# A change to a kernel

A Trainium2 kernel in raw Bass. Each change is traced through the code before it is run; then its result is given, and at the end why.

## The inputs

From the reference program:

~~~python
kernel_name = 'mk_decoder_preln_d2_seqx_r4_6f22cf'
~~~

The reference program's inputs, by name, type and shape:

~~~text
x: float32 [2, 512, 512]
ctx_2048: float32 [2, 1024, 512]
L0_attn_W_in: float32 [2048, 512]
L0_attn_conv_w: float32 [1024, 1024]
L0_attn_W_x: float32 [160, 1024]
L0_attn_W_dt: float32 [1024, 128]
L0_attn_b_dt: float32 [1024]
L0_attn_D: float32 [1024]
L0_attn_W_out: float32 [512, 1024]
L0_xattn_wq: float32 [512, 512]
L0_xattn_bq: float32 [512]
L0_xattn_wkv: float32 [1024, 512]
L0_xattn_bkv: float32 [1024]
L0_xattn_wp: float32 [512, 512]
L0_xattn_bp: float32 [512]
L0_ffn_sw1: float32 [256, 512]
L0_ffn_swg: float32 [256, 512]
L0_ffn_sw2: float32 [512, 256]
L0_ffn_rw1: float32 [16, 256, 128]
L0_ffn_rwg: float32 [16, 256, 128]
L0_ffn_rw2: float32 [16, 128, 256]
L0_ffn_Wg: float32 [16, 512]
L0_ffn_Wdown: float32 [128, 512]
L0_ffn_Wup: float32 [512, 128]
L0_ffn_biases: float32 [16]
L1_attn_qkv_w: float32 [6144, 512]
L1_attn_out_w: float32 [512, 2048]
L1_attn_gate_w: float32 [2048, 512]
L1_attn_norm_w: float32 [2048]
L1_xattn_Wq: float32 [512, 512]
L1_xattn_Wg: float32 [512, 512]
L1_xattn_bg: float32 [512]
L1_xattn_Wkv: float32 [1024, 512]
L1_xattn_Wo: float32 [512, 512]
L1_ffn_gate_w: float32 [2048, 512]
L1_ffn_up_w: float32 [2048, 512]
L1_ffn_down_w: float32 [512, 2048]
~~~

## The kernel

This version passes the check below. Parts that the changes do not touch are left out, as marked.

~~~python
import numpy as np
import concourse.bass as bass
from concourse import mybir
F32 = mybir.dt.float32
BF16 = mybir.dt.bfloat16
U32 = mybir.dt.uint32
F32R = mybir.dt.float32r
ALU = mybir.AluOpType
ACT = mybir.ActivationFunctionType
AX = mybir.AxisListType
P = 128
TOK, DM = 1024, 512
TT, KD = TOK // P, DM // P
BANK = 512
CTX = 2048
CHUNK = 2 * P
# ... lines 17 to 29 left out
        self.xF = self.at("xF", [P, KD, TOK], F32, 16)
# ... lines 31 to 39 left out
        self.ps = nc.alloc_psum_tensor("ps", [P, 8, BANK], F32)
        self.f_rows = nc.dram_tensor("f_rows", (len(FJOBS), P, KD, BANK), F32, kind="Internal").ap()
    def at(self, name, shape, dt, kb):
        off = self.base + int(kb * 1024)
        return self.nc.alloc_sbuf_tensor_at(name, shape, dt, offset=off)
    def sem(self, name):
        s = self.nc.alloc_semaphore(name)
        self.stage_sems.append(s)
        return s
# ... lines 49 to 141 left out
def turn_and_split(c, tag, high, low, norm=None):
    nc = c.nc
    turned, high_done, low_done = c.sem(f"{tag}_turned"), c.sem(f"{tag}_high_done"), c.sem(f"{tag}_low_done")
    def tile_of(part, t):
        return part[:, :, t * P:(t + 1) * P]
    with nc.Block() as block:
        if norm:
            @block.gpsimd
            def _(pool):
                rstd_pool(c, norm[0], norm[1])
        @block.vector
        def _(dve):
            if norm:
                layernorm_dve(c, tag, *norm)
            for t in range(TT):
                dve.wait_ge(high_done, t + 1)
                nc.vector.tensor_tensor(tile_of(low, t), c.ps[:, t, :].rearrange("p (k t) -> p k t", k=KD),
                                        tile_of(high, t).bitcast(F32), ALU.subtract).then_inc(low_done, 1)
            dve.wait_ge(low_done, TT)
        @block.scalar
        def _(act):
            for t in range(TT):
                act.wait_ge(turned, t + 1)
                nc.scalar.activation(tile_of(high, t), c.ps[:, t, :].rearrange("p (k t) -> p k t", k=KD),
                                     ACT.Copy).then_inc(high_done, 1)
        @block.tensor
        def _(pe):
            for t in range(TT):
                if norm:
                    pe.wait_ge(norm[2], t + 1)
                for k in range(KD):
                    last = nc.tensor.transpose(c.ps[:, t, k * P:(k + 1) * P], c.xn[:, t, k * P:(k + 1) * P], c.ident[:])
                last.then_inc(turned, 1)
def product_of_parts(nc, out, lhsT, rhs, start, stop):
    nc.tensor.matmul(out, lhsT[0], rhs[0], start=start, stop=False)
    nc.tensor.matmul(out, lhsT[0], rhs[1], start=False, stop=False)
    return nc.tensor.matmul(out, lhsT[1], rhs[0], start=False, stop=stop)
def turn_normed(c, tag):
    nc = c.nc
    turned = c.sem(f"{tag}_turned")
    moved_act, moved_dve = c.sem(f"{tag}_moved_act"), c.sem(f"{tag}_moved_dve")
    with nc.Block() as block:
        @block.vector
        def _(dve):
            for t in range(1, TT, 2):
                dve.wait_ge(turned, t + 1)
                nc.vector.tensor_copy(c.xF[:, :, t * P:(t + 1) * P],
                                      c.ps[:, t, :].rearrange("p (k t) -> p k t", k=KD)).then_inc(moved_dve, 1)
        @block.scalar
        def _(act):
            for t in range(0, TT, 2):
                act.wait_ge(turned, t + 1)
                nc.scalar.activation(c.xF[:, :, t * P:(t + 1) * P],
                                     c.ps[:, t, :].rearrange("p (k t) -> p k t", k=KD), ACT.Copy).then_inc(moved_act, 1)
        @block.tensor
        def _(pe):
            for t in range(TT):
                for k in range(KD):
                    last = nc.tensor.transpose(c.ps[:, t, k * P:(k + 1) * P], c.xn[:, t, k * P:(k + 1) * P], c.ident[:])
                last.then_inc(turned, 1)
def mixer(c):
# ... lines 203 to 206 left out
    def parts(name, shape, high_at, low_at):
# ... lines 208 to 220 left out
    x_parts = parts("x", [P, KD, TOK], 16, 188)
# ... lines 222 to 230 left out
    SPLITS = [(in_x[0], winx[:, rows(0)], [w[:, rows(0)] for w in winx_parts]),
# ... lines 232 to 295 left out
    with nc.Block() as block:
# ... lines 297 to 300 left out
        def _(pe):
            for j, (n, m) in enumerate(JOBS):
                tok = slice(n * BANK, (n + 1) * BANK)
# ... lines 304 to 398 left out
        last = nc.vector.tensor_scalar(ints[:, j, :], src[:, j, :], -ROUND, None, ALU.add)
    return last
def cross_attention(c):
    nc = c.nc
    H, DH, KEYS = 16, 32, 1024
    KT = KEYS // P
# ... lines 405 to 409 left out
    wqT = c.at("b_wqT", [P, KD, DM], BF16, 123)
# ... lines 411 to 424 left out
    qF = c.at("b_qF", [P, KD, TOK], F32, 16)
# ... lines 426 to 446 left out
    NC = CTX // CHUNK
    in_k, in_v, in_wq, in_b = c.sem("b_in_k"), c.sem("b_in_v"), c.sem("b_in_wq"), c.sem("b_in_b")
    in_ctx = [c.sem(f"b_in_ctx{slot}") for slot in range(2)]
    w_high, w_low, ctx_high, ctx_low = (c.sem(f"b_{n}") for n in ("w_high", "w_low", "ctx_high", "ctx_low"))
    k_done, k_moved, v_done, v_moved = (c.sem(f"b_{n}") for n in ("k_done", "k_moved", "v_done", "v_moved"))
    normed, aggr_done, rstd_done = c.sem("b_normed"), c.sem("b_aggr_done"), c.sem("b_rstd_done")
    with nc.Block() as block:
        @block.sync
        def _(sp):
# ... lines 456 to 467 left out
            sp.wait_ge(w_low, 2)
# ... lines 469 to 473 left out
        def _(pe):
            for n in range(NC):
                pe.wait_ge(w_low, 1)
# ... lines 477 to 485 left out
                pe.wait_ge(w_low, 2)
# ... lines 487 to 495 left out
        def _(act):
            def high_context(n):
# ... lines 498 to 500 left out
                nc.scalar.activation(ctx_parts[0][:, n % 2], ctxT[:, n % 2], ACT.Copy).then_inc(ctx_high, 1)
            act.wait_ge(in_k, 16)
            nc.scalar.activation(wk_parts[0][:], wkT[:], ACT.Copy).then_inc(w_high, 1)
            high_context(0)
            act.wait_ge(in_v, 16)
            nc.scalar.activation(wv_parts[0][:], wvT[:], ACT.Copy).then_inc(w_high, 1)
# ... lines 507 to 519 left out
        def _(dve):
            def low_weights(i, raw, parts):
                dve.wait_ge(w_high, i + 1)
                nc.vector.tensor_tensor(parts[1][:], raw[:], parts[0][:].bitcast(F32), ALU.subtract).then_inc(w_low, 1)
            def low_context(n):
                dve.wait_ge(ctx_high, n + 1)
                nc.vector.tensor_tensor(ctx_parts[1][:, n % 2], ctxT[:, n % 2], ctx_parts[0][:, n % 2].bitcast(F32),
                                        ALU.subtract).then_inc(ctx_low, 1)
# ... lines 528 to 553 left out
    SOURCES = ([(wq_int, wqT, m) for m in range(KD)] + [(wp_int, wpT, m) for m in range(KD)]
               + [(xq, xqF, t) for t in range(TT)])
    def turn_target(j):
        _, dst, m = SOURCES[j]
# ... lines 558 to 560 left out
    with nc.Block() as block:
# ... lines 562 to 580 left out
        def _(act):
            for j in range(0, len(SOURCES), 2):
                act.wait_ge(turned, j + 1)
                nc.scalar.activation(turn_target(j), turned_bank(j), ACT.Copy).then_inc(turned_act, 1)
# ... lines 585 to 587 left out
            nc.scalar.activation(swp_row[:], c.ps[:, 6, :], ACT.Copy).then_inc(spread_moved, 1)
# ... lines 589 to 595 left out
    with nc.Block() as block:
# ... lines 597 to 617 left out
        def _(act):
            act.wait_ge(scales_ready, 2)
            for j in range(2 * KD):
                n, m = j // KD, j % KD
                act.wait_ge(q_scaled, j + 1)
                nc.scalar.activation(qF[:, m, n * BANK:(n + 1) * BANK], q_raw[:, j % 2, :], ACT.Identity,
                                     bias=bq[:, m:m + 1]).then_inc(q_ready, 1)
    GROUPS = [(b, f) for b in range(2) for f in range(KD)]
    NG, QT = len(GROUPS), BANK // P
    UNITS = 4 * QT
    PAIRS = 2 * NG
    TILES, NT = 4 * KT, 4 * KT * NG
    TURNS_PER = 2 * KT // 4
    NSS = PAIRS * TURNS_PER
# ... lines 632 to 636 left out
    job_done, job_read = c.sem("b_job_done"), c.sem("b_job_read")
    nm_split, ones_set, vones_set = (c.sem(f"b_{n}") for n in ("nm_split", "ones_set", "vones_set"))
# ... lines 639 to 645 stand in the diff
        g, here = slot // SLOTS, len(JOBS)
        JOBS += [("max", gg, u) for gg in range(1, NG) for u in range(UNITS) if max(0, SLOTS * (gg - 1) - LEAD + u) == slot]
        q = (slot - 3) // (2 * TURNS_PER) - 1
        if slot == 2 * (TURNS_PER * (q + 1) + 1) + 1 and 0 <= q < PAIRS:
            JOBS.append(("pair", q, 0))
        if g + 1 < NG and slot % SLOTS == TURN_AT:
# ... lines 652 to 656 left out
    with nc.Block() as block:
        @block.gpsimd
        def _(pool):
            def split_group(g, part):
                b, f = GROUPS[g]
                k, q = KF[:, f, b * KEYS:(b + 1) * KEYS], qF[:, f, b * BANK:(b + 1) * BANK]
                if part == 0:
                    for h in range(4):
                        pool.wait_ge(in_st[(g - 1) % 2][h], 96 * ((g - 1) // 2 + 1))
                src, parts = ((k, k_parts), (q, q_parts))[part % 2]
                if part < 2:
                    nc.gpsimd.tensor_copy(parts[:, 0, :], src).then_inc(split_done, 1)
                else:
                    pool.wait_ge(split_done, 2 + 4 * (g - 1) + part - 1)
                    nc.gpsimd.tensor_tensor(parts[:, 1, :], src, parts[:, 0, :].bitcast(F32), ALU.subtract).then_inc(split_done, 1)
# ... lines 672 to 691 left out
        def _(sp):
            def stack(g, h):
# ... lines 694 to 696 left out
                if g >= 2:
                    sp.wait_ge(st_done, TILES * (g - 2) + 2 * KT * (h // 2 + 1))
                for place, part in enumerate((0, 0, 1)):
                    sp.dma_start(kS[place * DH:(place + 1) * DH, s_, h, :].bitcast(F32),
                                 k_parts[rows, part, :].bitcast(F32)).then_inc(in_st[s_][h], 16)
                for place, part in enumerate((0, 1, 0)):
                    sp.dma_start(qS[place * DH:(place + 1) * DH, s_, h, :].bitcast(F32),
                                 q_parts[rows, part, :].bitcast(F32)).then_inc(in_st[s_][h], 16)
            def maxima(g):
                s_ = g % 2
                sp.wait_ge(nm_split, 2 * (g + 1))
                for part in range(2):
                    for h in range(4):
                        sp.dma_start(qS[96 + part:97 + part, s_, h, :].bitcast(F32),
                                     nm_parts[h * QT:(h + 1) * QT, s_, part, :].bitcast(F32)).then_inc(in_rows[s_], 16)
# ... lines 712 to 779 left out
        def _(act):
            (b, f) = GROUPS[0]
            nc.scalar.activation(k_parts[:, 0, :], KF[:, f, b * KEYS:(b + 1) * KEYS], ACT.Copy).then_inc(split_done, 1)
            nc.scalar.activation(q_parts[:, 0, :], qF[:, f, b * BANK:(b + 1) * BANK], ACT.Copy).then_inc(split_done, 1)
            def move_result(q):
                act.wait_ge(av_done, KT * (q + 1))
                if q >= 1:
                    act.wait_ge(job_done, JOBS.index(("pair", q - 1, 0)) + 1)
                nc.scalar.activation(oT[:], c.ps[:, 7, :], ACT.Copy).then_inc(o_moved, 1)
# ... lines 789 to 797 left out
        def _(dve):
            def job(j):
# ... lines 800 to 805 left out
                elif kind == "turn":
# ... lines 807 to 811 left out
                    nc.vector.tensor_tensor(nm_parts[:, g % 2, 1, :], turned, nm_parts[:, g % 2, 0, :].bitcast(F32),
                                            ALU.subtract).then_inc(nm_split, 1)
# ... lines 814 to 827 left out
            nc.vector.tensor_tensor(k_parts[:, 1, :], KF[:, f, b * KEYS:(b + 1) * KEYS], k_parts[:, 0, :].bitcast(F32),
                                    ALU.subtract).then_inc(split_low, 1)
            dve.wait_ge(split_done, 2)
            nc.vector.tensor_tensor(q_parts[:, 1, :], qF[:, f, b * BANK:(b + 1) * BANK], q_parts[:, 0, :].bitcast(F32),
                                    ALU.subtract).then_inc(split_low, 1)
# ... lines 833 to 841 left out
    with nc.Block() as block:
# ... lines 843 to 863 left out
        def _(act):
            for t in range(TT):
                act.wait_ge(oturned, t + 1)
                nc.scalar.activation(oqF[:, :, t * P:(t + 1) * P], obank(t), ACT.Copy).then_inc(oturned_moved, 1)
# ... lines 868 to 880 left out
def experts(c):
    nc = c.nc
    E, LAT, HID, SCALE = 16, 128, 256, 2.5
# ... lines 884 to 889 left out
    wgT = c.at("c_wgT", [P, KD, E], F32, 68)
# ... lines 891 to 927 left out
    HALF = E // 2
    SPLITS = [(loaded, w[:, h * HALF:(h + 1) * HALF], [p_[:, h * HALF:(h + 1) * HALF] for p_ in parts])
              for loaded, w, parts in ((in_r1, r1T, r1_parts), (in_rg, rgT, rg_parts)) for h in range(2)]
    with nc.Block() as block:
# ... lines 932 to 956 left out
        def _(act):
            act.wait_ge(logit_done, 1)
            nc.scalar.activation(prob[:].rearrange("p t e -> p (t e)"), c.ps[:, 6, 0:TT * E], ACT.Sigmoid).then_inc(prob_done, 1)
            for n in range(2):
                act.wait_ge(lat_done, n + 1)
                nc.scalar.activation(xl_parts[0][:, n * BANK:(n + 1) * BANK], c.ps[:, 4 + n, :], ACT.Copy).then_inc(lat_moved, 1)
            for j, (n, m) in enumerate(JOBS):
                loaded, src, dst = SPLITS[j]
                act.wait_ge(loaded, 16)
                nc.scalar.activation(dst[0], src, ACT.Copy).then_inc(r_high, 1)
# ... lines 967 to 973 left out
        def _(dve):
# ... lines 975 to 993 left out
            for n in range(2):
                dve.wait_ge(lat_moved, n + 1)
                tok = slice(n * BANK, (n + 1) * BANK)
                nc.vector.tensor_tensor(xl_parts[1][:, tok], c.ps[:, 4 + n, :], xl_parts[0][:, tok].bitcast(F32),
                                        ALU.subtract).then_inc(lat_low, 1)
            for j, (n, m) in enumerate(JOBS):
                _, src, dst = SPLITS[j]
                dve.wait_ge(r_high, j + 1)
                nc.vector.tensor_tensor(dst[1], src, dst[0].bitcast(F32), ALU.subtract).then_inc(r_low, 1)
# ... lines 1003 to 1010 left out
    with nc.Block() as block:
        @block.tensor
        def _(pe):
            pe.wait_ge(lat_low, 2)
            pe.wait_ge(r_low, len(SPLITS))
# ... lines 1016 to 1088 left out
def linear_attention(c):
    nc = c.nc
    H, D = 32, 64
    PAIRS, GP = H // 2, 4
    G, CH = PAIRS // GP, TT // 2
    F = H * D
    at = 52.0
# ... lines 1096 to 1109 left out
    x_parts = [c.at("d_x_high", [P, KD, TOK], F32R, 16), take("x_low", [P, KD, TOK], F32R, 16)]
    v = take("v", [P, TT, DM], F32, 16)
    qF = take("qF", [P, TOK], F32, 4)
    qD = take("qD", [P, TOK], F32, 4)
    kF = take("kF", [P, TOK], F32, 4)
# ... lines 1115 to 1118 left out
    S = take("S", [P, CH - 1, 2, P], F32, 3)
# ... lines 1120 to 1130 left out
    bdec = c.at("d_bdec", [P, PAIRS], F32, 50.75)
    nw = c.at("d_nw", [P, PAIRS], F32, 51)
# ... lines 1133 to 1136 left out
    in_p, w_high, w_low = ([c.sem(f"d_{n}_{i}") for i in "qkg"] for n in ("in_p", "w_high", "w_low"))
# ... lines 1138 to 1141 left out
    proj_done, proj_moved = c.sem("d_proj_done"), c.sem("d_proj_moved")
# ... lines 1143 to 1149 left out
    c_splits = [(in_cw, 16, ctx.wkT[:], [w[:] for w in ctx.wk_parts]),
                (in_cx, 16, ctx.ctxT[:, 0], [x[:, 0] for x in ctx.ctx_parts]),
                (in_cw, 32, ctx.wvT[:], [w[:] for w in ctx.wv_parts]),
# ... lines 1153 to 1158 stand in the diff
        return 4 * min(SG * (i + 1) + 1, PAIRS) + TT * i
    def pair_weights(sp, p):
        for i, name in enumerate(("d_wq", "d_wk", "d_wg")):
            if p >= 1:
                sp.wait_ge(w_low[i], p)
# ... lines 1164 to 1188 left out
    with nc.Block() as block:
        @block.sync
        def _(sp):
# ... lines 1192 to 1194 left out
            for p in range(PAIRS):
# ... lines 1196 to 1212 left out
                if p % GP == 0:
                    g = p // GP
                    if g >= 1:
                        sp.wait_ge(proj_done, first_job(GP * (g - 1)) + 6 + TT)
# ... lines 1217 to 1221 left out
            sp.wait_ge(proj_done, first_job(PAIRS - GP) + 6 + TT)
            sp.dma_start(ctx.wkT[:], tiled(c.dram["e_wkT"])).then_inc(in_cw, 16)
            output_weights(sp, SUMS - 1)
            sp.wait_ge(proj_done, first_job(PAIRS - 1) + 4)
            sp.wait_ge(w_low[2], PAIRS)
# ... lines 1227 to 1239 left out
        def _(pe):
# ... lines 1241 to 1260 left out
                                 stop=True).then_inc(out_done, 1)
# ... lines 1262 to 1268 stand in the diff
                                            [x[:, k, n * BANK:(n + 1) * BANK] for x in x_parts], k == 0, k == KD - 1)
# ... lines 1270 to 1280 stand in the diff
                for t in range(TT):
                    j = first_job(GP * g) + 6 + t
                    pe.wait_ge(proj_moved, j - 1)
                    for k in range(KD):
                        last = product_of_parts(nc, c.ps[:, j % 2, :], [x[:, k, t * P:(t + 1) * P] for x in x_parts],
                                                [w[:, k, :] for w in wv_parts], k == 0, k == KD - 1)
                    last.then_inc(proj_done, 1)
            def products(p, b):
                if b == 0:
                    pe.wait_ge(proj_moved, first_job(p) + 4)
# ... lines 1291 to 1293 left out
                for ch in range(CH):
                    tok = slice((b * CH + ch) * P, (b * CH + ch + 1) * P)
                    for hh in range(2):
                        rows = slice(hh * D, (hh + 1) * D)
                        last = nc.tensor.matmul(c.ps[:, 2 + (j + hh) % 2, ch * P:(ch + 1) * P], kF[rows, tok], qF[rows, tok],
# ... lines 1299 to 1309 left out
            def updates(p):
                pe.wait_ge(t_moved, 2 * (p + 1))
                if p % GP == 0:
                    pe.wait_ge(proj_moved, first_job(p) + 6 + TT)
# ... lines 1314 to 1364 left out
            gates(0)
            values(0)
            for p in range(PAIRS):
                products(p, 0)
                turn_keys(p)
                if p + 1 < PAIRS:
                    queries_keys(p + 1, 0, 1)
                products(p, 1)
                if p + 1 < PAIRS:
# ... lines 1374 to 1376 left out
                if p + 1 < PAIRS:
                    queries_keys(p + 1, 2, 4)
# ... lines 1379 to 1386 stand in the diff
            sum_outputs(SUMS - 1)
        @block.scalar
        def _(act):
            def pair(p, first=0, last=6):
# ... lines 1391 to 1397 stand in the diff
                        act.wait_ge(qd_done, 2 * p)
                    if i == 2 and p >= 1:
                        act.wait_ge(t_done, 2 * p)
# ... lines 1401 to 1407 stand in the diff
                    if i % 2 == 1 and p + 1 < PAIRS:
                        high_weights(p + 1, i // 2)
            def values(g):
                j = first_job(GP * g) + 6
                if g >= 1:
                    act.wait_ge(o_done, 2 * GP * g)
                for t in range(TT):
                    act.wait_ge(proj_done, j + t + 1)
                    nc.scalar.activation(v[:, t, :], c.ps[:, (j + t) % 2, :], ACT.Silu).then_inc(proj_moved, 1)
# ... lines 1417 to 1421 left out
            def high_gated(p, b):
                tok = slice(b * BANK, (b + 1) * BANK)
# ... lines 1424 to 1426 left out
                nc.scalar.activation(ga_parts[0][:, p % SG, tok], ga[:, p % 2, tok], ACT.Copy).then_inc(ga_high, 1)
            def high_outputs(i):
# ... lines 1429 to 1431 left out
                nc.scalar.activation(wo_parts[0][:], wo[:], ACT.Copy).then_inc(wo_high, 1)
            def high_weights(p, i):
                act.wait_ge(in_p[i], 16 * (p + 1))
                if p >= 1:
                    act.wait_ge(w_low[i], p)
                nc.scalar.activation(w3_parts[0][:, i], w3[:, i], ACT.Copy).then_inc(w_high[i], 1)
            def high_values(g):
# ... lines 1439 to 1441 left out
                nc.scalar.activation(wv_parts[0][:], wv[:], ACT.Copy).then_inc(wv_high, 1)
            for n in range(2):
                act.wait_ge(acc_turned, n + 1)
                nc.scalar.activation(accF[:, n * BANK:(n + 1) * BANK], c.ps[:, n, :], ACT.Copy).then_inc(acc_moved, 1)
            for i in range(3):
                high_weights(0, i)
            for t in range(TT):
                act.wait_ge(x_turned, t + 1)
                nc.scalar.activation(tile_of(x_parts[0], t), x_bank(t), ACT.Copy).then_inc(x_high, 1)
            high_values(0)
            pair(0)
            values(0)
            for p in range(PAIRS):
# ... lines 1455 to 1464 stand in the diff
                        high_gated(p, b)
                if p + 1 < PAIRS:
                    for b in range(2):
                        high_gated(p, b)
                if p % SG == SG - 1 and p + 1 < PAIRS:
                    high_outputs(p // SG)
                if p % GP == GP - 2 and p + 2 < PAIRS:
                    high_values(p // GP + 1)
                if p + 1 < PAIRS and (p + 1) % GP == 0:
                    values((p + 1) // GP)
            for i, (loaded, count, raw, parts) in enumerate(c_splits):
# ... lines 1476 to 1479 left out
                nc.scalar.activation(parts[0], raw, ACT.Copy).then_inc(c_high, 1)
        @block.gpsimd
        def _(pool):
# ... lines 1483 to 1486 left out
            for p in range(PAIRS):
                pool.wait_ge(in_g[p % 3], 32 * (p // 3 + 1))
# ... lines 1489 to 1495 stand in the diff
                                            qdec[:, p % 3, :].unsqueeze(1).to_broadcast([P, CH, P]),
                                            ALU.mult).then_inc(qd_done, 1)
                for b in range(2):
# ... lines 1499 to 1501 left out
                    tok = slice(b * BANK, (b + 1) * BANK)
                    nc.gpsimd.tensor_tensor(sqsum[:, tok], sqsum[:, tok], sq[:, b, :], ALU.add).then_inc(sqsum_done, 1)
        @block.vector
        def _(dve):
# ... lines 1506 to 1532 left out
            def round_weights(parts):
                for _ in range(parts):
                    (weight_scales, weight_round)[weight_part[0] % 2](weight_part[0] // 2)
                    weight_part[0] += 1
# ... lines 1537 to 1574 left out
            def gate(p, b):
                tok = slice(b * BANK, (b + 1) * BANK)
                dve.wait_ge(sq_done, 2 * p + b + 1)
                nc.vector.scalar_tensor_tensor(ga[:, p % 2, tok], c.ps[:, 6 + b, :], nw[:, p:p + 1],
                                               ga[:, p % 2, tok], ALU.mult, ALU.mult).then_inc(ga_done, 1)
            def low_gated(p, b):
                tok = slice(b * BANK, (b + 1) * BANK)
                dve.wait_ge(ga_high, 2 * p + b + 1)
                nc.vector.tensor_tensor(ga_parts[1][:, p % SG, tok], ga[:, p % 2, tok],
                                        ga_parts[0][:, p % SG, tok].bitcast(F32), ALU.subtract).then_inc(ga_low, 1)
            def low_outputs(i):
                dve.wait_ge(wo_high, i + 1)
                nc.vector.tensor_tensor(wo_parts[1][:], wo[:], wo_parts[0][:].bitcast(F32), ALU.subtract).then_inc(wo_low, 1)
            def context_low(i):
                loaded, count, raw, parts = c_splits[i]
                dve.wait_ge(c_high, i + 1)
# ... lines 1591 to 1597 stand in the diff
                    if g == 0:
                        nc.vector.tensor_copy(y[:, t, :], c.ps[:, 2 + j % 2, :]).then_inc(a_moved, 1)
                    else:
                        nc.vector.tensor_tensor(y[:, t, :], c.ps[:, 2 + j % 2, :], y[:, t, :], ALU.add).then_inc(a_moved, 1)
            def low_weights(p, i):
                if p < PAIRS:
                    dve.wait_ge(w_high[i], p + 1)
                    nc.vector.tensor_tensor(w3_parts[1][:, i], w3[:, i], w3_parts[0][:, i].bitcast(F32),
                                            ALU.subtract).then_inc(w_low[i], 1)
            def low_values(g):
                dve.wait_ge(wv_high, g + 1)
                nc.vector.tensor_tensor(wv_parts[1][:], wv[:], wv_parts[0][:].bitcast(F32), ALU.subtract).then_inc(wv_low, 1)
            def low_x(t):
                dve.wait_ge(x_high, t + 1)
                nc.vector.tensor_tensor(tile_of(x_parts[1], t), x_bank(t), tile_of(x_parts[0], t).bitcast(F32),
                                        ALU.subtract).then_inc(x_low, 1)
# ... lines 1614 to 1627 left out
            round_weights(2)
# ... lines 1629 to 1631 left out
            round_weights(2 * UNITS_FIRST - 2)
            for p in range(PAIRS):
                mask_products(p, 0)
# ... lines 1635 to 1652 stand in the diff
                    low_values(p // GP + 1)
                if p + 1 < PAIRS:
                    round_weights(1)
                low_weights(p + 2, 2)
                for b in range(2):
                    gate(p, b)
                    if p == PAIRS - 1:
                        low_gated(p, b)
                if p % GP == GP - 1 and p + 1 < PAIRS:
# ... lines 1662 to 1667 stand in the diff
        self.wqT = c.at("e_wqT", [P, KD, DM], F32, 52)
        self.wgT = c.at("e_wgT", [P, KD, DM], F32, 60)
# ... lines 1670 to 1675 left out
        self.qF = c.at("e_qF", [P, KD, TOK], F32, 116)
        self.z = c.at("e_z", [P, 2 * KD, BANK], F32, 132)
        self.v = c.at("e_v", [P, self.ST, KD, self.W], F32, 146.5)
# ... lines 1679 to 1684 stand in the diff
    W = P + 1
    NC, TILES = CTX // CHUNK, CHUNK // P
# ... lines 1687 to 1689 left out
    kf, v, ex, blocks, bg = g.kf, g.v, g.ex, g.blocks, g.bg
    in_w, in_b = c.sem("e_in_w"), c.sem("e_in_b")
# ... lines 1692 to 1697 stand in the diff
    with nc.Block() as block:
        @block.sync
        def _(sp):
            sp.dma_start(bg[:], c.dram["e_bg"]).then_inc(in_b, 16)
            sp.dma_start(blocks[:], c.dram["e_blocks"]).then_inc(in_b, 16)
            for n in range(2, NC):
                if n >= 4:
                    sp.wait_ge(ctx_low, n - 3)
                sp.dma_start(ctx.ctxT[:, n % 2], tiled(c.dram["ctxT"])[:, :, n * CHUNK:(n + 1) * CHUNK]).then_inc(in_ctx[n % 2], 16)
            for w, name in ((g.wqT, "e_wqT"), (g.wgT, "e_wgT")):
                sp.dma_start(w[:], tiled(c.dram[name])).then_inc(in_w, 16)
# ... lines 1709 to 1711 left out
        def _(pe):
# ... lines 1713 to 1715 left out
            for j in range(ST):
                if j >= 2 * TILES:
                    pe.wait_ge(ctx_low, j // TILES - 1)
                if j == 3:
                    pe.wait_ge(ms_done, 1)
# ... lines 1721 to 1726 stand in the diff
                    last.then_inc(done, 1)
        @block.scalar
        def _(act):
            def high_context(n):
                act.wait_ge(in_ctx[n % 2], 16 * (n // 2))
                act.wait_ge(v_done, (n - 1) * TILES)
                nc.scalar.activation(ctx.ctx_parts[0][:, n % 2], ctx.ctxT[:, n % 2], ACT.Copy).then_inc(ctx_high, 1)
            for j in range(ST):
# ... lines 1735 to 1741 left out
                if j % TILES == TILES - 1 and j // TILES + 2 < NC:
                    high_context(j // TILES + 2)
                nc.scalar.activation(v[:, j, :, 0:P], c.ps[:, 4 + j % 4, :].rearrange("p (k d) -> p k d", k=KD),
                                     ACT.Copy).then_inc(v_ready, 1)
# ... lines 1746 to 1752 left out
        def _(dve):
            def low_context(n):
# ... lines 1755 to 1760 stand in the diff
            for t in range(TT):
# ... lines 1762 to 1764 left out
            for j in range(ST):
                if j >= TILES and j % TILES == 0 and j // TILES + 1 < NC:
                    low_context(j // TILES + 1)
                if j == TILES:
                    layernorm_dve(c, "e", aggr_done, rstd_done, normed)
# ... lines 1770 to 1776 stand in the diff
    size = ap.shape[-1] // n
# ... lines 1778 to 1792 left out
def mx_round(c, step, steps, rounded, src, aux, n):
# ... lines 1794 to 1804 left out
    for i in range(n):
        dve.wait_ge(step, first + 2 * n + i + 1)
        vector.tensor_tensor(srcs[i], srcs[i], auxs[i], ALU.subtract).then_inc(rounded, 1)
# ... lines 1808 to 1811 left out
def mx_feed_forward(c):
# ... lines 1813 to 1816 left out
    def parts(name, shape, kb, size):
# ... lines 1818 to 1824 left out
    xF = [c.at("f_x_high", [P, KD, TOK], F32R, 16), c.at("f_x_low", [P, KD, TOK], F32R, 165)]
# ... lines 1826 to 1855 left out
    TURNS = [("w", j, r) for j in range(2) for r in range(KD)] + FIRST
    for s in range(STEPS + LAG):
        TURNS += x_turns(s) + h_turns(s) + (w_turns(s) if s < STEPS else [])
    TURN_AT = {e: i for i, e in enumerate(TURNS)}
# ... lines 1860 to 1870 left out
    gate_done, gate_ready = c.sem("e_gate_done"), c.sem("e_gate_ready")
# ... lines 1872 to 1877 stand in the diff
        return slice(n * BANK, (n + 1) * BANK)
# ... lines 1879 to 1887 left out
    def turn_parts(e):
# ... lines 1889 to 1892 left out
        if e[0] == "x":
            return [p_[:, :, e[1] * P:(e[1] + 1) * P] for p_ in xF]
# ... lines 1895 to 1899 left out
    with nc.Block() as block:
        @block.sync
        def _(sp):
            sp.dma_start(e.woT[:], tiled(c.dram["e_woT"])).then_inc(in_wo, 16)
            sp.wait_ge(kv_done, 2)
            for j in range(len(FJOBS)):
                if j >= 2:
                    sp.wait_ge(turned, TURN_AT[("w", j - 2, KD - 1)] + 1)
# ... lines 1908 to 1925 left out
        def _(dve):
            steps = [0]
            def low(e):
                i, (high, low_) = TURN_AT[e], turn_parts(e)
                dve.wait_ge(high_done, i + 1)
                nc.vector.tensor_tensor(low_, turn_bank(e), high.bitcast(F32), ALU.subtract).then_inc(low_done, 1)
# ... lines 1932 to 1942 left out
            def unit_round(u):
# ... lines 1944 to 1946 left out
                mx_round(c, step, steps, rounded, unit_rows(u), aux[:], 2)
# ... lines 1948 to 1958 stand in the diff
                    col = m % 2 * W
# ... lines 1960 to 1963 left out
            for j, (n, m) in enumerate(JOBS):
                dve.wait_ge(q_exp, j + 1)
# ... lines 1966 to 1974 stand in the diff
                dve.wait_ge(gz_done, j + 1)
                dve.wait_ge(num_done, j + 1)
                nc.vector.tensor_tensor(e.gF[:, m, tokens(b)], c.ps[:, 2 + j % 2, :], e.gz[:, j % 2, :], ALU.mult).then_inc(ag_done, 1)
                low(TURNS[j])
            for t in range(TT):
# ... lines 1980 to 1989 left out
                elif t == 5:
# ... lines 1991 to 1993 left out
            for s in range(STEPS + LAG):
# ... lines 1995 to 2008 left out
                if s < STEPS:
                    dve.wait_ge(silu_done, s + 1)
                    dve.wait_ge(u_done, s + 1)
                    if s >= HR:
                        dve.wait_ge(turned, TURN_AT[("h", s - HR)] + 1)
# ... lines 2014 to 2026 left out
        def _(pe):
# ... lines 2028 to 2048 left out
            def denominator(j):
# ... lines 2050 to 2053 left out
                nc.tensor.matmul(c.ps[:, j % 2, :], e.ksum[:, b, m, :], e.qF[:, m, tokens(b)],
                                 start=True, stop=True).then_inc(den_done, 1)
            def numerator(j):
# ... lines 2057 to 2059 left out
                nc.tensor.matmul(c.ps[:, 2 + j % 2, :], e.kv[:, b, m, :], e.qF[:, m, tokens(b)],
# ... lines 2061 to 2067 left out
                                                start=s == 0, stop=s == ST // 2 - 1)
                last.then_inc(kv_done, 1)
# ... lines 2070 to 2078 stand in the diff
                if j >= 1:
                    denominator(j - 1)
# ... lines 2081 to 2089 stand in the diff
                numerator(j)
                turn(TURNS[j])
            for t in range(TT):
                pe.wait_ge(ag_done, KD * (1 + t // 4))
                if t == 0:
                    pe.wait_ge(gate_ready, NJ)
# ... lines 2096 to 2105 left out
            for s in range(STEPS + LAG):
# ... lines 2107 to 2110 left out
                if s < STEPS:
# ... lines 2112 to 2115 left out
                    pe.wait_ge(low_done, TURN_AT[("x", t)] + 1)
                    pe.wait_ge(low_done, TURN_AT[("w", 3 * n + 1, KD - 1)] + 1)
# ... lines 2118 to 2123 left out
                if s >= LAG:
                    d = s - LAG
                    pe.wait_ge(low_done, TURN_AT[("w", 3 * (d // TT) + 2, KD - 1)] + 1)
                    pe.wait_ge(low_done, TURN_AT[("h", d)] + 1)
# ... lines 2128 to 2131 left out
                    for k in range(KD):
                        last = product_of_parts(nc, c.ps[:, 6 + d % 2, :], [p_[:, d % 2, k, :] for p_ in hF],
# ... lines 2134 to 2136 left out
        def _(act):
            def high(e):
                act.wait_ge(turned, TURN_AT[e] + 1)
                if e[0] == "w" and e[2] == 0:
# ... lines 2141 to 2143 left out
                    elif n >= 2:
                        act.wait_ge(g_done, TT * (n - 1))
                        act.wait_ge(u_done, TT * (n - 1))
# ... lines 2147 to 2152 stand in the diff
                    act.wait_ge(q_ready, j - 1)
                nc.scalar.activation(e.ex[:, j % 2, :], c.ps[:, 4 + j % 2, :], ACT.Relu, scale=-1.0).then_inc(q_min, 1)
                act.wait_ge(q_min, j + 1)
                nc.scalar.activation(e.ex[:, j % 2, :], e.ex[:, j % 2, :], ACT.Exp, scale=-1.0).then_inc(q_exp, 1)
            for j, (n, m) in enumerate(JOBS):
                act.wait_ge(gate_done, j + 1)
                nc.scalar.activation(e.gF[:, m, tokens(n)], c.ps[:, 6 + j % 2, :], ACT.Sigmoid,
# ... lines 2160 to 2252 left out
~~~

## The check

Each version is built for the chip and then run in the instruction-level simulator with its race detector on. The run must end, and the outputs must be finite and agree with the reference within bounds. A version can fail by a data race, a semaphore race, a deadlock, NaN or inf, wrong values, a read of memory that it has not written, or a refusal by the build. The simulator fills memory that was never written with NaN and refuses most reads of bytes that still belong to an earlier tile.

## Change 1, to the kernel above

~~~diff
--- before.py
+++ after.py
@@ -639,7 +639,7 @@
     st_done, exp_done, av_done = (c.sem(f"b_{n}") for n in ("st_done", "exp_done", "av_done"))
     o_moved, inv_done = c.sem("b_o_moved"), c.sem("b_inv_done")
     SLOTS = 2 * TURNS_PER * 2
-    LEAD, TURN_AT = 4, 13
+    LEAD, TURN_AT = 6, 11
     JOBS, JOBS_AT = [("max", 0, u) for u in range(UNITS)] + [("turn", 0, 0)], []
     FIRST_JOBS = len(JOBS)
     for slot in range(2 * NSS + 5):
@@ -1153,6 +1153,8 @@
                 (in_cx, 32, ctx.ctxT[:, 1], [x[:, 1] for x in ctx.ctx_parts])]
     def first_job(p):
         return 6 * p + (0 if p == 0 else TT * (1 + (p - 1) // GP))
+    def part_of(p, i):
+        return (i % 2, i // 2) if p == 0 else (i // 2, i % 2)
     def a_jobs(p):
         return 4 * p + TT * (max(p - 1, 0) // SG)
     def sum_job(i):
@@ -1262,7 +1264,7 @@
             def project(j, i, n):
                 if j >= 2:
                     pe.wait_ge(proj_moved, j - 1)
-                if j < 2:
+                if j < 4:
                     pe.wait_ge(x_low, 4 * (n + 1))
                 for k in range(KD):
                     last = product_of_parts(nc, c.ps[:, j % 2, :], [w[:, i, k, :] for w in w3_parts],
@@ -1270,11 +1272,12 @@
                 last.then_inc(proj_done, 1)
             def queries_keys(p, first, last):
                 for i in range(first, last):
-                    pe.wait_ge(w_low[i // 2], p + 1)
-                    project(first_job(p) + i, i // 2, i % 2)
-            def gates(p):
+                    part, n = part_of(p, i)
+                    pe.wait_ge(w_low[part], p + 1)
+                    project(first_job(p) + i, part, n)
+            def gates(p, halves=(0, 1)):
                 pe.wait_ge(w_low[2], p + 1)
-                for n in range(2):
+                for n in halves:
                     project(first_job(p) + 4 + n, 2, n)
             def values(g):
                 pe.wait_ge(wv_low, g + 1)
@@ -1379,8 +1382,10 @@
                 updates(p)
                 if p + 2 < PAIRS:
                     gates(p + 1)
-                elif p + 1 == PAIRS:
-                    gates(p)
+                elif p + 2 == PAIRS:
+                    gates(p + 1, (0,))
+                else:
+                    gates(p, (1,))
                 outputs(p)
                 if p + 1 < PAIRS and (p + 1) % GP == 0:
                     values((p + 1) // GP)
@@ -1391,7 +1396,8 @@
                 j = first_job(p)
                 for i in range(first, last):
                     act.wait_ge(proj_done, j + i + 1)
-                    tok = slice(i % 2 * BANK, (i % 2 + 1) * BANK)
+                    part, n = part_of(p, i) if i < 4 else (2, i - 4)
+                    tok = slice(n * BANK, (n + 1) * BANK)
                     src = c.ps[:, (j + i) % 2, :]
                     if i == 0 and p >= 1:
                         act.wait_ge(a_done, a_jobs(p - 1) + 4)
@@ -1401,7 +1407,7 @@
                     if i == 4 and p >= 2:
                         act.wait_ge(ga_low, 2 * (p - 1))
                     if i < 4:
-                        dst = (qF, kF)[i // 2][:, tok]
+                        dst = (qF, kF)[part][:, tok]
                         nc.scalar.activation(dst, src, ACT.Silu).then_inc(proj_moved, 1)
                     else:
                         nc.scalar.activation(ga[:, p % 2, tok], src, ACT.Sigmoid).then_inc(proj_moved, 1)
@@ -1455,10 +1461,10 @@
                 if p + 2 < PAIRS:
                     pair(p + 1)
                 elif p + 1 < PAIRS:
-                    pair(p + 1, 0, 4)
+                    pair(p + 1, 0, 5)
                 else:
-                    pair(p, 4, 6)
                     high_outputs(SUMS - 1)
+                    pair(p, 5, 6)
                 for b in range(2):
                     squares(p, b)
                     if p + 1 == PAIRS:
@@ -1489,7 +1495,7 @@
                 if p >= 1:
                     pool.wait_ge(o_done, 2 * p)
                 for n in range(2):
-                    pool.wait_ge(proj_moved, first_job(p) + n + 1)
+                    pool.wait_ge(proj_moved, first_job(p) + (2 * n if p == 0 else n) + 1)
                     tok = slice(n * BANK, (n + 1) * BANK)
                     nc.gpsimd.tensor_tensor(qD[:, tok].rearrange("p (c i) -> p c i", i=P),
                                             qF[:, tok].rearrange("p (c i) -> p c i", i=P),
@@ -1591,7 +1597,7 @@
                 nc.vector.tensor_tensor(parts[1], raw, parts[0].bitcast(F32), ALU.subtract).then_inc(c_low, 1)
             def add_outputs(g, between=None):
                 for t in range(TT):
-                    if between and t < len(c_splits):
+                    if between and t < 2:
                         between(t)
                     j = sum_job(g) + t
                     dve.wait_ge(a_done, j + 1)
@@ -1635,18 +1641,19 @@
                 decay_keys(p)
                 if p % SG == 0 and p > 0:
                     low_outputs(p // SG - 1)
-                if p >= 1:
+                if 1 <= p < PAIRS - 1:
                     for b in range(2):
                         low_gated(p - 1, b)
                 mask_products(p, 1)
                 if p % SG == 0 and p > 0:
                     add_outputs(p // SG - 1)
                 if 1 <= p < PAIRS - 1:
-                    round_weights(1)
+                    round_weights(2 if p == PAIRS - 3 else 1)
                 low_weights(p + 2, 0)
                 states(p)
                 if p == PAIRS - 1:
-                    round_weights(1)
+                    for b in range(2):
+                        low_gated(p - 1, b)
                     low_outputs(SUMS - 1)
                 low_weights(p + 2, 1)
                 if p % GP == GP - 1 and p + 1 < PAIRS:
@@ -1662,6 +1669,7 @@
                     round_weights(2 * UNITS_GROUP)
             add_outputs(SUMS - 1, context_low)
     c.rms = sqsum, ones, ms, y
+    c.context_rest = c_splits[2:]
 class GatedTensors:
     def __init__(self, c):
         self.ST, self.W = CTX // P, P + 1
@@ -1679,6 +1687,9 @@
         self.gF = c.at("e_gF", [P, KD, TOK], F32, 165)
         self.blocks = c.at("e_blocks", [P, P], F32, 206)
         self.bg = c.at("e_bg", [P, KD], F32, 50.5)
+        self.x_parts = [c.at("e_x_high", [P, KD, TOK], F32R, 16), c.at("e_x_low", [P, KD, TOK], F32R, 181)]
+        self.wq_parts = [c.at("e_wq_high", [P, KD, DM], F32R, 197), c.at("e_wq_low", [P, KD, DM], F32R, 52)]
+        self.wg_parts = [c.at("e_wg_high", [P, KD, DM], F32R, 32), c.at("e_wg_low", [P, KD, DM], F32R, 60)]
 def gated_cross_attention(c):
     nc = c.nc
     ST, F = CTX // P, 2048
@@ -1692,6 +1703,7 @@
     in_ctx = [c.sem(f"e_in_ctx{slot}") for slot in range(2)]
     ctx_high, ctx_low = c.sem("e_ctx_high"), c.sem("e_ctx_low")
     sum_done, ms_done, rs_done, x_done = (c.sem(f"e_{n}") for n in ("sum_done", "ms_done", "rs_done", "x_done"))
+    rest_low = c.sem("e_rest_low")
     k_done, k_exp, k_min, k_ready = (c.sem(f"e_{n}") for n in ("k_done", "k_exp", "k_min", "k_ready"))
     v_done, v_ready, ones_set = c.sem("e_v_done"), c.sem("e_v_ready"), c.sem("e_ones_set")
     normed, aggr_done, rstd_done = c.sem("e_normed"), c.sem("e_aggr_done"), c.sem("e_rstd_done")
@@ -1721,6 +1733,10 @@
                 for bank, parts, freed, done in ((j % 4, ctx.wk_parts, k_ready, k_done), (4 + j % 4, ctx.wv_parts, v_ready, v_done)):
                     if j >= 4:
                         pe.wait_ge(freed, j - 3)
+                    if j == 0 and bank == 4:
+                        pe.wait_ge(rest_low, 1)
+                    elif j == TILES:
+                        pe.wait_ge(rest_low, 2)
                     for k in range(KD):
                         rows = [x[:, j // TILES % 2, k, j % TILES * P:(j % TILES + 1) * P] for x in ctx.ctx_parts]
                         last = product_of_parts(nc, c.ps[:, bank, :], rows, [w[:, k, :] for w in parts], k == 0, k == KD - 1)
@@ -1755,6 +1771,8 @@
                 dve.wait_ge(ctx_high, n - 1)
                 nc.vector.tensor_tensor(ctx.ctx_parts[1][:, n % 2], ctx.ctxT[:, n % 2], ctx.ctx_parts[0][:, n % 2].bitcast(F32),
                                         ALU.subtract).then_inc(ctx_low, 1)
+            for _, _, raw, parts in c.context_rest:
+                nc.vector.tensor_tensor(parts[1], raw, parts[0].bitcast(F32), ALU.subtract).then_inc(rest_low, 1)
             dve.wait_ge(sum_done, 1)
             nc.vector.tensor_scalar(c.var_eps[:], c.ps[:, 7, 0:TT], 1.0 / F, 1e-5, ALU.mult, ALU.add).then_inc(ms_done, 1)
             dve.wait_ge(rs_done, 1)
@@ -1770,7 +1788,7 @@
                 dve.wait_ge(k_exp, j + 1)
                 nc.vector.scalar_tensor_tensor(kf[:, j, :], c.ps[:, j % 4, :], 0.0, ex[:, j % 2, :],
                                                ALU.max, ALU.add).then_inc(k_ready, 1)
-    turn_normed(c, "e")
+    turn_and_split(c, "e_t", *g.x_parts)
 FP8_ROUND = 1.5 * 2.0 ** 20
 FP8_SMALL = 2.0 ** -6
 def mx_parts(ap, n):
@@ -1872,6 +1890,9 @@
     den_done, z_shifted, z_ready, gz_done, num_done, ag_done = (
         c.sem(f"e_{n}") for n in ("den_done", "z_shifted", "z_ready", "gz_done", "num_done", "ag_done"))
     e_out_done, e_added = c.sem("e_out_done"), c.sem("e_added")
+    w_high, w_low = c.sem("e_w_high"), c.sem("e_w_low")
+    SPLITS = [(e.wqT, e.wq_parts), (e.wgT, e.wg_parts)]
+    INVERSES, LATE_INVERSES = {0: 0, 2: 1, 4: 2, 6: 3}, {1: 4, 2: 5, 4: 6, 5: 7}
     JOBS = [(n, m) for n in range(2) for m in range(KD)]
     NJ = len(JOBS)
     def tokens(n):
@@ -1948,11 +1969,15 @@
                 if u < XU:
                     dve.wait_ge(rounded, 2 * (u + 1))
                     mx_times(nc.vector, unit_rows(u), scale[:, u % 4, :]).then_inc(quantised, 1)
-            def inverse(j):
+            def shift(j):
                 dve.wait_ge(den_done, j + 1)
                 nc.vector.tensor_scalar(e.z[:, j, :], c.ps[:, j % 2, :], 1e-6, None, ALU.add).then_inc(z_shifted, 1)
+            def inverse(j):
                 dve.wait_ge(z_shifted, j + 1)
                 nc.vector.reciprocal(e.z[:, j, :], e.z[:, j, :]).then_inc(z_ready, 1)
+            for i, (raw, parts_) in enumerate(SPLITS):
+                dve.wait_ge(w_high, i + 1)
+                nc.vector.tensor_tensor(parts_[1][:], raw[:], parts_[0][:].bitcast(F32), ALU.subtract).then_inc(w_low, 1)
             for b in range(2):
                 dve.wait_ge(kv_done, b + 1)
                 for m in range(KD):
@@ -1966,9 +1991,13 @@
                 nc.vector.scalar_tensor_tensor(e.qF[:, m, tokens(n)], c.ps[:, 4 + j % 2, :], 0.0, e.ex[:, j % 2, :],
                                                ALU.max, ALU.add).then_inc(q_ready, 1)
                 if j >= 1:
-                    inverse(j - 1)
-            inverse(NJ - 1)
+                    shift(j - 1)
+                    if j - 1 in INVERSES:
+                        inverse(INVERSES[j - 1])
+            shift(NJ - 1)
             for j, (b, m) in enumerate(JOBS):
+                if j in LATE_INVERSES:
+                    inverse(LATE_INVERSES[j])
                 dve.wait_ge(gate_ready, j + 1)
                 dve.wait_ge(z_ready, j + 1)
                 nc.vector.tensor_tensor(e.gz[:, j % 2, :], e.z[:, j, :], e.gF[:, m, tokens(b)], ALU.mult).then_inc(gz_done, 1)
@@ -2070,9 +2099,10 @@
             for j, (n, m) in enumerate(JOBS):
                 if j >= 2:
                     pe.wait_ge(q_ready, j - 1)
+                pe.wait_ge(w_low, 1)
                 for k in range(KD):
-                    last = nc.tensor.matmul(c.ps[:, 4 + j % 2, :], e.wqT[:, k, m * P:(m + 1) * P],
-                                            c.xF[:, k, tokens(n)], start=k == 0, stop=k == KD - 1)
+                    last = product_of_parts(nc, c.ps[:, 4 + j % 2, :], [w_[:, k, m * P:(m + 1) * P] for w_ in e.wq_parts],
+                                            [x[:, k, tokens(n)] for x in e.x_parts], k == 0, k == KD - 1)
                 last.then_inc(q_done, 1)
                 if j == 1:
                     pe.wait_ge(kv_ready, 2 * NJ)
@@ -2081,9 +2111,10 @@
             for j, (n, m) in enumerate(JOBS):
                 if j >= 2:
                     pe.wait_ge(gate_ready, j - 1)
+                pe.wait_ge(w_low, 2)
                 for k in range(KD):
-                    last = nc.tensor.matmul(c.ps[:, 6 + j % 2, :], e.wgT[:, k, m * P:(m + 1) * P],
-                                            c.xF[:, k, tokens(n)], start=k == 0, stop=k == KD - 1)
+                    last = product_of_parts(nc, c.ps[:, 6 + j % 2, :], [w_[:, k, m * P:(m + 1) * P] for w_ in e.wg_parts],
+                                            [x[:, k, tokens(n)] for x in e.x_parts], k == 0, k == KD - 1)
                 last.then_inc(gate_done, 1)
                 if j == 0:
                     denominator(NJ - 1)
@@ -2147,6 +2178,8 @@
                 elif e[0] == "h" and e[1] >= 2:
                     act.wait_ge(out_done, e[1] - 1)
                 nc.scalar.activation(turn_parts(e)[0], turn_bank(e), ACT.Copy).then_inc(high_done, 1)
+            for raw, parts_ in SPLITS:
+                nc.scalar.activation(parts_[0][:], raw[:], ACT.Copy).then_inc(w_high, 1)
             for j in range(NJ):
                 act.wait_ge(q_done, j + 1)
                 if j >= 2:
~~~

### Trace

1. Hunks in order.
 - Cross attention: `LEAD, TURN_AT` go from 4, 13 to 6, 11, which moves "max" and "turn" jobs.
 - New `part_of`. For p = 0, i = 0..3 it gives (0,0), (1,0), (0,1), (1,1).
 - `project` waits on `x_low` for j < 4. `queries_keys` uses `part_of`. `gates` takes `halves`.
 - PE tail: gate half 0 of the last pair moves to iteration 14, and half 1 stays in iteration 15.
 - ACT `pair`: slice and destination follow `part_of`. The tail becomes `pair(p + 1, 0, 5)`, then `high_outputs`, then `pair(p, 5, 6)`.
 - Pool: the `proj_moved` threshold becomes 2n + 1 for p = 0.
 - DVE: `between` runs for t < 2, `low_gated(14)` moves later, and `round_weights` is shifted.
 - `c.context_rest`, semaphore `rest_low`, and PE waits at j = 0 and j = TILES.
 - New `x_parts`, `wq_parts`, `wg_parts`; `turn_and_split` replaces `turn_normed`; products are split with `w_high` and `w_low`.
 - `shift` is separated from `inverse`, with two tables.

2. LEAD and TURN_AT. KT = 8 gives TURNS_PER = 4 and SLOTS = 16. Unit u of group gg falls at slot max(0, 16(gg-1) - 6 + u), so u = 15 is at residue 9 and the turn is at residue 11. Before, these were 11 and 13. The gap of two slots is unchanged and the turn still follows all 16 maxima. Job bodies are left out in part, so whether the earlier start suits the split is not decided here.

3. Does pair 0's new order find its x? Job 0 is (q, n=0), job 1 (k, n=0), job 2 (q, n=1), job 3 (k, n=1). The wait `if j < 4: pe.wait_ge(x_low, 4 * (n + 1))` asks for 4, 4, 8, 8. Tokens 0..511 are tiles 0..3, so each job's moving operand exists. `w_low[part]` ≥ 1 covers the low weights, and their high parts were read by DVE to make those.

4. Do the consumers find q and k? ACT computes `part, n = part_of(p, i) if i < 4 else (2, i - 4)`, so job 2 lands in qF[:, 512:1024]. Pool waits for `first_job(0) + 2n + 1`, which is 1 and 3, the counts after jobs 0 and 2. `products(0, 0)` waits for `proj_moved` 4, all four. These agree.

5. Who recycles the weight parts? `w3_parts[0][:, i]` has no pair index, so pair 1's high weights overwrite pair 0's. The unchanged line at the end of the ACT loop is `if i % 2 == 1 and p + 1 < PAIRS: high_weights(p + 1, i // 2)`. At p = 0, i = 1 this calls `high_weights(1, 0)`, which writes `w3_parts[0][:, 0]`, the query weights.
 Its waits are `in_p[0]` ≥ 32 and `w_low[0]` ≥ 1, preceded by the loop's `act.wait_ge(proj_done, j + i + 1)`, here 2.

6. What does `proj_done` = 2 prove now? In the old order jobs 0 and 1 were both query jobs, so the two readers of part 0 were finished. In the new order jobs 0 and 1 are (q, n=0) and (k, n=0). Job 2 is `project(2, 0, 1)`, whose matmuls take `[w[:, i, k, :] for w in w3_parts]` with i = 0, the same bytes ACT is about to replace.

7. Does any other wait hold ACT back until job 2 is done?
 - `in_p[0]` ≥ 32 comes from the sync queue's loads. `pair_weights` for p = 1 waits for `w_low[0]` ≥ 1, the DVE subtraction of pair 0, which does not depend on job 2. Its remaining lines are partly left out, but the old order needed no wait on the third job to free part 0.
 - `w_low[0]` ≥ 1 was already met before job 0.
 - ACT's moves of jobs 0 and 1 need only jobs 0 and 1.
 Conversely, job 2 waits for `proj_moved` ≥ 1, `x_low` ≥ 8 and `w_low[0]` ≥ 1, none of which orders it against ACT's later write. Job 2 has 12 matmuls and may still be running when ACT has moved job 1. The Trainium skill's overview says engines run in parallel and synchronise only through semaphores. So PE's read of `w3_parts[0][:, 0]` and ACT's write are unordered in the printed lines.

8. Does the same happen for keys or low parts? At i = 3, `proj_done` is 4, so all q and k jobs of pair 0 are complete before `high_weights(1, 1)`. For p ≥ 1 `part_of` gives the old order. The low part of q is rewritten by `low_weights(1, 0)` after `w_high[0]` ≥ 2; its call for pair 1 is left out, so it is not counted.

9. Tail of linear attention. Pair 15's gate half 0 needs `ga_low` ≥ 28, pairs 0..13. `low_gated(13)` runs in DVE iteration 14 under `1 <= p < PAIRS - 1`, ahead of any wait on that gate. `low_gated(14)` waits for `ga_high` from ACT's iteration 14, and no later pair reuses slot 0 of `ga`. No cycle appears. PE's half 1 waits for `proj_moved` up to job first + 3, which `pair(15, 0, 5)` supplies.

10. Context remainder. ACT still makes all four high parts in `for i, (loaded, count, raw, parts) in enumerate(c_splits)`. DVE makes the last two low parts in the next block and raises `rest_low` to 2. PE waits for 1 before wv at j = 0 and for 2 at j = TILES, before slot 1 of the context. With TILES = 2, `low_context(2)` comes at j = 2 on DVE, after both.

11. Gated layer. x_low is 4·1024·4 = 16 KiB, at 181 to 197. wq_high is 8 KiB, at 197 to 205, below blocks at 206. gF is at 165 to 181 and wg_high at 32 to 40. wq_low lies on wqT, an elementwise in-place subtraction. `w_low` 1 and 2 precede the two loops. The inverses cover 0..3 early and 4..7 at j = 1, 2, 4, 5, each before its `z_ready` use.

12. Weighing. The deciding fault is step 7: pair 0's jobs are interleaved but the recycling test `i % 2 == 1` still frees the query weights after job 1. No printed wait orders the accesses, so the race detector should report it whatever the timing. Wrong values could follow, but the race is met first. The expected failure is a data race on `w3_parts[0][:, 0]`.

Verdict before the run: it fails with a data race (chance of passing: 5 in 100).

### Result

The version failed with a data race.

~~~text
RaceCondition: Single-core race (core 0)
READ(d_w3_high_7900) without proper synchronization with prior op WRITE(d_w3_high_7900) which is Activation instruction #563, but this READ is only synchronized with Activation instructions through #561.
Prior Instruction I-11701 : ACT Activation wait:S[d_w_low_q]>=1 out=[dt.float32r@d_w3_high_7900_set:[[1536, 128], [1, 512]]] in=[dt.float32@d_w3_7899_set:[[1536, 128], [1, 512]], 0, 1, 0] func=ActivationFunctionType.Copy  update:S[d_w_high_q]++1
Current Instruction I-8370 :  PE Matmult wait:S[d_x_low]>=8 out=[dt.float32@ps_set:[[4096, 128], [1, 512]]] in=[dt.float32r@d_x_high_7905_set+512:[[4096, 128], [1, 512]], dt.float32r@d_w3_high_7900_set:[[1536, 128], [1, 128]]] start_tensor_calc=True stop_tensor_calc=False tile_size=(128, 128) tile_position=(0, 0) 
~~~

## Trying a fix

Step 7 found it: I-11701, `d_w_low_q` ≥ 1, is `high_weights(1, 0)`; I-8370, `d_x_low` ≥ 8, is job 2. Recycling must follow `part` and `n`. Step 10 missed the same slip: load n = 3 overwrites `ctxT[:, 1]` before the moved subtraction, so it must await `rest_low` 2.

~~~diff
--- before.py
+++ after.py
@@ -1412,6 +1412,6 @@
                     else:
                         nc.scalar.activation(ga[:, p % 2, tok], src, ACT.Sigmoid).then_inc(proj_moved, 1)
-                    if i % 2 == 1 and p + 1 < PAIRS:
-                        high_weights(p + 1, i // 2)
+                    if n == 1 and p + 1 < PAIRS:
+                        high_weights(p + 1, part)
             def values(g):
                 j = first_job(GP * g) + 6
@@ -1714,4 +1714,6 @@
             sp.dma_start(blocks[:], c.dram["e_blocks"]).then_inc(in_b, 16)
             for n in range(2, NC):
+                if n == 3:
+                    sp.wait_ge(rest_low, 2)
                 if n >= 4:
                     sp.wait_ge(ctx_low, n - 3)
~~~

For p = 0 the query part is now rewritten after `proj_done` 3 and the key part after 4; later pairs keep their order. The sync queue's new wait depends only on two DVE subtractions that wait for nothing in their block, so it adds no cycle. The remaining risk is a further hidden fault: new SBUF places, `denominator` waits or the earlier `LEAD` resting on left-out lines. Chance of passing: 77 in 100.

The patched version passed the check.

The run confirms that both hunks together pass the check; no chip run was made. Weight recycling by `part` and `n` cures the reported race and keeps the interleaving. The `rest_low` wait was not tested alone. "overwrites `ctxT[:, 1]` before the moved subtraction" is too firm: nothing ordered load n = 3 against that read, so either could come first.

## Why change 1 failed

The rule is in the Trainium skill's architecture overview: engines run in parallel and unsynchronised access to the same memory is a real hazard. Before the change, jobs 0 and 1 were both query jobs, so `proj_done` 2 covered every reader of the part. A chip could multiply by pair 1's high weights, so it could be harmed too (not run).

The trace in hindsight. Steps 5 to 7 decided it and hold: the recycling test, `proj_done` = 2, and job 2's unordered read.

Step 10 is incomplete: it checked PE and DVE but not the sync queue. By the printed lines the load for n = 3 had no wait that ordered it after the deferred subtraction. The failing run stopped at the first race, so no run reported this second one. The patched version closes it with `if n == 3: sp.wait_ge(rest_low, 2)`.

Step 11 is inexact in one place: the waits for `w_low` 1 and 2 do not precede the two loops but stand inside them, ahead of each job's products. The products are still held until the low weights exist.

Step 2 left the job bodies open, step 7 leaned partly on unseen `pair_weights` lines, and step 8 left the `low_weights` call open. The message settles step 7, since the checker found no order, and the pass shows no checker failure from step 2. The pass does not settle step 8 for the failing version, because the repair also delays the `w_high[0]` count that `low_weights(1, 0)` waits for.

To carry over. When jobs sharing a buffer are reordered, recheck every refill of it, and ask whether its waits still cover the buffer's last reader. When a read is deferred to a later block, check that block's writes to the same bytes, loads among them.
